# A change to a kernel

A Trainium2 kernel in raw Bass. Each change is traced through the code before it is run; then its result is given, and at the end why.

## The inputs

The reference program's inputs, by name, type and shape:

~~~text
L0_attn_x: float32 [4, 512, 128]
L0_attn_W_in: float32 [576, 128]
L0_attn_dw_weight: float32 [256, 4]
L0_attn_dw_bias: float32 [256]
L0_attn_W_bc: float32 [4096, 256]
L0_attn_W_out: float32 [128, 256]
L0_attn_skip: float32 [256]
L0_attn_A_log: float32 [32, 32]
L0_attn_dt_bias: float32 [32]
L0_ffn_w1_w: float32 [512, 128]
L0_ffn_w1_s: float32 [512]
L0_ffn_w2_w: float32 [512, 128]
L0_ffn_w2_s: float32 [512]
L0_ffn_h1_w: float32 [512, 512]
L0_ffn_h1_s: float32 [512]
L0_ffn_h2_w: float32 [512, 512]
L0_ffn_h2_s: float32 [512]
L0_ffn_w3_w: float32 [128, 512]
L0_ffn_w3_s: float32 [128]
L1_attn_norm_w: float32 [128]
L1_attn_Wq: float32 [128, 1024]
L1_attn_Wkv: float32 [128, 2048]
L1_attn_Wout: float32 [1024, 128]
L1_attn_Wg: float32 [128, 16]
L1_ffn_w1_w: float32 [512, 128]
L1_ffn_w1_s: float32 [512]
L1_ffn_w2_w: float32 [512, 128]
L1_ffn_w2_s: float32 [512]
L1_ffn_h1_w: float32 [512, 512]
L1_ffn_h1_s: float32 [512]
L1_ffn_h2_w: float32 [512, 512]
L1_ffn_h2_s: float32 [512]
L1_ffn_w3_w: float32 [128, 512]
L1_ffn_w3_s: float32 [128]
~~~

## The kernel

This version passes the check below. Parts that the changes do not touch are left out, as marked.

~~~python
from contextlib import ExitStack
import concourse.bass as bass
from concourse import mybir
F32 = mybir.dt.float32
ACT = mybir.ActivationFunctionType
ALU = mybir.AluOpType
AX = mybir.AxisListType
P = 128
B, T, D = 4, 512, 128
TOK = B * T
TILES = TOK // P
TPB = T // P
# ... lines 13 to 24 left out
HEADS, DHEAD = 16, 64
# ... lines 26 to 34 left out
        self.bank = [self.banks[:, i] for i in range(8)]
# ... lines 36 to 55 left out
def front(k, m, ins, scratch):
    nc = k.nc
    with ExitStack() as ctx:
# ... lines 59 to 65 left out
        mv = sb("mv", P, TILES, 2)
        std = sb("std", P, TILES)
        rstd = sb("rstd", P, TILES)
# ... lines 69 to 178 left out
        def _(dve):
# ... lines 180 to 206 left out
            for hf in range(2):
                dve.wait_ge(s["dk_ready"], hf + 1)
                raw = DKB[hf][:].rearrange("p (t c) -> p t c", c=PCOL)[:, :, 0:H]
                dve.tensor_tensor(dt[:, hf * 256:(hf + 1) * 256].rearrange("p (t h) -> p t h", h=H), raw,
                                  dtb[:].unsqueeze(1).broadcast_to([P, half, H]), ALU.add).then_inc(s["biased"], 1)
# ... lines 212 to 217 left out
            dve.scalar_tensor_tensor(out=fm, in0=kd, scalar=K_MAX, in1=dt, op0=ALU.mult,
                                     op1=ALU.mult).then_inc(s["fm"], 1)
            dve.reciprocal(rdt, dt).then_inc(s["rdt"], 1)
# ... lines 221 to 225 left out
            for f in range(2):
                dve.tensor_tensor(by_lane(0, f), by_token(dt, f), by_token(ex[:, 0], f), ALU.mult).then_inc(s["ab"], 1)
            dve.wait_ge(s["exF"], 2)
            for f in range(2):
                dve.tensor_tensor(by_lane(1, f), by_token(dt, f), by_token(ex[:, 1], f), ALU.mult).then_inc(s["ab"], 1)
# ... lines 231 to 238 left out
            for i in range(NBLK):
# ... lines 240 to 243 left out
                for q in range(STEPS):
# ... lines 245 to 247 left out
                    for n, a in enumerate(order):
                        if j > 0:
                            dve.wait_ge(rec, 4 * (j - 1) + 3 + n)
                        if a == 0:
                            dve.tensor_tensor(T2[:, n].rearrange("p c (h n) -> p c h n", n=N),
                                              BETA[:, :, j].unsqueeze(1).unsqueeze(3).broadcast_to([P, 2, G4, N]),
                                              entry(last, 0).rearrange("p c (h n) -> p c h n", n=N), ALU.mult).then_inc(rec, 1)
                        else:
                            dve.tensor_tensor(T2[:, n], C[:, i % 2, q].unsqueeze(1).broadcast_to([P, 2, HN]),
                                              entry(last, 1), ALU.mult).then_inc(rec, 1)
                    for n, a in enumerate(order):
                        dve.wait_ge(rec, 4 * j + 1 + n)
                        dve.tensor_tensor(entry(now, 1 - a), entry(last, 1 - a), T2[:, n], ALU.add).then_inc(rec, 1)
            dve.wait_ge(s["de_loaded"], 16 * HG)
            dve.wait_ge(s["abT_taken"], 2)
            dve.tensor_tensor(de[:, 1].rearrange("p (h n) -> p h n", n=N), de[:, 0].rearrange("p (h n) -> p h n", n=N),
                              feL[:].unsqueeze(2).broadcast_to([P, G4, N]), ALU.mult).then_inc(s["de"], 1)
# ... lines 265 to 267 left out
            for row in range(2):
                for pair in range(2):
                    e = end[:, 2 * row * HN:(2 * row + 2) * HN].rearrange("p (c q h n) -> p q h c n", c=2, q=2, h=2)
                    dd = de[:, row].rearrange("p (q h n) -> p q h n", q=2, h=2)[:, pair]
                    dve.tensor_tensor(phi[:, pair, row].rearrange("p (h c n) -> p h c n", h=2, c=2), e[:, pair],
                                      dd.unsqueeze(2).broadcast_to([P, 2, 2, N]), ALU.mult).then_inc(s["phi"], 1)
        @block.tensor
        def _(pe):
# ... lines 276 to 307 left out
            for n in range(2 * B):
                b, c = divmod(n, 2)
                if n < 2:
                    pe.wait_ge(s["value"], 2 * B - 1 + n)
# ... lines 312 to 314 left out
            for g in range(TILES // 2):
                if g < 2:
                    pe.wait_ge(s["gate"], 2 * B - 1 + g)
# ... lines 318 to 332 left out
            pe.wait_ge(s["pfT_taken"], B)
            flat = AB[:].rearrange("p h n -> p (h n)")
            for t in range(TILES + 1):
# ... lines 336 to 341 left out
                if t > 0:
                    for q in range(2):
                        pe.wait_ge(s["lng"], 2 * (t - 1) + q + 1)
                        if t > 1:
                            pe.wait_ge(s["D"], 2 * (t - 2) + q + 1)
                        pe.matmul(LGB[q][:], ones_le[:], lng[:, (t - 1) % 2, q * 512:(q + 1) * 512]).then_inc(s["LG"], 1)
            pe.wait_ge(s["wp_loaded"], 32)
            for e, q in enumerate(PREPARED):
                t = split(q)[0]
                if e < 2:
                    pe.wait_ge(s["D"], 2 * TILES - 1 + e)
# ... lines 353 to 362 left out
        def _(act):
            act.preload_act_table_set("sqrt_and_others")
            for hf in range(2):
                act.wait_ge(s["vare"], hf + 1)
                ts = slice(hf * TILES // 2, (hf + 1) * TILES // 2)
                act.activation(std[:, ts], std[:, ts], ACT.Sqrt).then_inc(s["std"], 1)
            act.preload_act_table_set("natural_log_exp_and_others")
            act.wait_ge(s["a_loaded"], 16 * (HG + 1))
            act.activation(A[:], A[:], ACT.Exp).then_inc(s["aexp"], 1)
            act.activation(alog[0:H, :], alog[0:H, :], ACT.Exp).then_inc(s["aexp"], 1)
# ... lines 373 to 379 left out
            for hf in range(2):
                act.activation(e2[:, 1, hf * 256:(hf + 1) * 256].rearrange("p (t h) -> p t h", h=H), raw[hf], ACT.Exp,
                               scale=-1.0).then_inc(s["exp2"], 1)
            act.activation(e2[:, 0], dt, ACT.Exp).then_inc(s["exp2"], 1)
            act.wait_ge(s["capped"], 1)
            act.activation(e2[:, 1], e2[:, 1], ACT.Ln, bias=1.0).then_inc(s["ln2"], 1)
            act.activation(e2[:, 0], e2[:, 0], ACT.Ln, bias=1.0).then_inc(s["ln2"], 1)
            act.wait_ge(s["ln2"], 1)
            act.activation(kd, e2[:, 1], ACT.Exp, scale=-1.0).then_inc(s["kd"], 1)
            act.wait_ge(s["fm"], 1)
            act.activation(lf, fm, ACT.Ln, bias=1.0).then_inc(s["lf"], 1)
            act.wait_ge(s["LF"], 1)
            act.activation(ex[:, 0], LPB[:], ACT.Exp).then_inc(s["exF"], 1)
            act.wait_ge(s["LF"], 2)
            act.activation(ex[:, 1], LFB[:], ACT.Exp, scale=-1.0).then_inc(s["exF"], 1)
            act.activation(ex[:, 2], LFB[:], ACT.Exp).then_inc(s["exF"], 1)
# ... lines 396 to 399 left out
            act.activation(exi, LPB[:], ACT.Exp, scale=-1.0).then_inc(s["exF"], 1)
            def value(n):
                b, c = divmod(n, 2)
                act.wait_ge(s["conv"], n + 1)
                act.activation(m["valueT"][:, c, b * T:(b + 1) * T], BGB[n % 2][:], ACT.Silu,
                               bias=db[:, c:c + 1]).then_inc(s["value"], 1)
# ... lines 406 to 415 left out
            def det_log(t):
                for q in range(2):
# ... lines 418 to 420 left out
                    act.activation(lng[:, t % 2, q * 512:(q + 1) * 512], GB[q][:], ACT.Ln).then_inc(s["lng"], 1)
            def det_exp(t):
                for q in range(2):
# ... lines 424 to 426 left out
                    act.activation(Dt[:, t % 2, q * 512:(q + 1) * 512], LGB[q][:], ACT.Exp, scale=-1.0).then_inc(s["D"], 1)
                act.wait_ge(s["D"], 2 * t + 2)
# ... lines 429 to 460 left out
        def _(pool):
# ... lines 462 to 473 left out
            for f in range(2):
                own = k.ident[0:PCOL, 0:PCOL].rearrange("p (z f i j) -> p z f j i", z=2, f=2, i=G4)[:, :, f]
                pool.tensor_tensor(emask[:, f * 16:(f + 1) * 16].rearrange("p (j i) -> p j i", i=G4), own[:, 0], own[:, 1],
                                   ALU.add).then_inc(s["em"], 1)
            pool.wait_ge(s["em"], 3)
            pool.wait_ge(s["aexp"], 2)
            pool.tensor_tensor(AB[:], alog[:].unsqueeze(1).broadcast_to([PCOL, H, N]),
                               emask[:].unsqueeze(2).broadcast_to([PCOL, H, N]), ALU.mult).then_inc(s["AB"], 1)
# ... lines 482 to 484 left out
            for tap in range(KC):
                pool.tensor_tensor(wk[:, tap], w_in[:, DI + PCOL:], dwb[:, :, tap], ALU.mult).then_inc(s["wk"], 1)
            def alpha(i):
                for q in range(STEPS):
# ... lines 489 to 492 left out
                    pool.tensor_tensor(C[:, i % 2, q].rearrange("p (h n) -> p h n", n=N),
                                       col.unsqueeze(2).broadcast_to([P, G4, N]),
                                       A[:].rearrange("p (h n) -> p h n", n=N), ALU.mult).then_inc(s["alpha"], 1)
# ... lines 496 to 507 left out
            pool.tensor_tensor(pf[:, :, 0:H], per_token(dt), per_token(dt), ALU.mult).then_inc(s["pf"], 1)
            pool.wait_ge(s["fm"], 1)
            pool.tensor_scalar(pf[:, :, H:PCOL], per_token(fm), 1.0, 1.0, ALU.add, ALU.mult).then_inc(s["pf"], 1)
            alpha(2)
            for f in range(2):
                pool.tensor_tensor(factor(0, f), by_head(rdt, f), by_head(exi, f), ALU.mult).then_inc(s["factors"], 1)
# ... lines 514 to 527 left out
        mm = pe.matmul(bank, m["valueT"][:, c, t * P:(t + 1) * P], w, start=(c == 0), stop=(c == 1))
    return mm
def mix(k, m, ins, scratch, weights):
    nc = k.nc
    EARLY = TILES - TPB
    UNITS = TILES * HG
    PAIRS = UNITS // 2
# ... lines 535 to 539 left out
    with ExitStack() as ctx:
# ... lines 541 to 567 left out
        std = sb("mx_std", P, EARLY)
        rstd = sb("mx_rstd", P, EARLY)
        eps = sb("mx_eps", P, 1)
        junk = sb("mx_junk", P, D)
        rows = m["gateT"][:, 0].rearrange("p (t d) -> p t d", d=D)
# ... lines 573 to 598 left out
        def _(sp):
            sp.dma_start(w_out[:], ins["w_out"].rearrange("(c p) d -> p c d", p=P)).then_inc(s["o_loaded"], 16)
            sp.dma_start(skip[:], ins["skip"].rearrange("(c p) -> p c", p=P), allow_slow_non_contiguous=True).then_inc(s["o_loaded"], 16)
            for n in range(PAIRS):
# ... lines 603 to 621 left out
        def _(pe):
# ... lines 623 to 656 left out
            def outputs(q):
# ... lines 658 to 665 left out
                for i in range(4):
                    row = slice(32 * i, 32 * i + 32)
                    mm = pe.matmul(YG[row, 0:2 * N + P], uz[:, t % 2, f, P * j + 32 * i:P * j + 32 * i + 32], bp[:, q // 2 % RB, :, q % 2, i],
                                   start=(j == 0), stop=(j == 3 and not carried(t)))
                if carried(t):
                    for i in range(4):
                        row = slice(32 * i, 32 * i + 32)
                        mm = pe.matmul(YG[row, 2 * N:2 * N + P], hz[:, f, P * j + 32 * i:P * j + 32 * i + 32], qk[:, q % RQ, 0, i // 2],
                                       start=False, stop=(j == 3))
                if j == 1:
                    for i in range(4):
                        row = slice(32 * i, 32 * i + 32)
                        mm = pe.matmul(YG[row, 2 * N:2 * N + P], own[:, f, row], m["valueT"][:, f, t * P:(t + 1) * P],
# ... lines 679 to 691 left out
            def project_out(t):
                pe.wait_ge(s["yg_done"], 2 * t + 2)
                for f in range(2):
                    mm = pe.matmul(TP[:, P:2 * P], yg[:, t % 2, f], w_out[:, f], start=(f == 0), stop=(f == 1))
                mm.then_inc(s["out"], 1)
# ... lines 697 to 705 left out
            for p in range(2 - LEAD, PAIRS + 2):
                if 0 <= p < PAIRS:
                    scores(2 * p)
                    scores(2 * p + 1)
                for u in range(2):
                    if 0 <= p + 1 < PAIRS:
                        turn_both(2 * p + 2 + u)
                    if 2 <= p + LEAD < PAIRS:
                        project(2 * (p + LEAD) + u)
                if p >= 3 and p % 2 == 1:
# ... lines 716 to 719 left out
                    if f == 1:
                        project_out(t)
                if 0 <= p < PAIRS:
# ... lines 723 to 725 left out
        def _(act):
# ... lines 727 to 738 left out
            def root(g):
# ... lines 740 to 742 left out
                act.activation(nr[:, g % 2], ss[:, g % 2], ACT.Sqrt).then_inc(s["root"], 1)
# ... lines 744 to 773 left out
            def moments(t):
                act.wait_ge(s["x"], t + 1)
                act.activation(junk[:], k.x[:, t], ACT.Copy, scale=-1.0 / D, accum_out=nmean[:, t:t + 1]).then_inc(s["mean"], 1)
                act.wait_ge(s["mean"], t + 1)
                act.activation(junk[:], k.x[:, t], ACT.Square, bias=nmean[:, t:t + 1],
                               accum_out=var[:, t:t + 1]).then_inc(s["var"], 1)
            def deviation(b):
                own = slice(b * TPB, (b + 1) * TPB)
                act.wait_ge(s["eps"], 1)
                act.wait_ge(s["var"], TPB * (b + 1))
                act.activation(std[:, own], var[:, own], ACT.Sqrt, scale=1.0 / D, bias=eps[:, 0:1]).then_inc(s["std"], 1)
# ... lines 785 to 795 left out
            for p in range(2 - LEAD, PAIRS + 2):
                if 0 <= p < PAIRS:
                    copy_scores(p)
                if 2 <= p + LEAD - 1 < PAIRS:
                    root(p + LEAD - 1)
                if 0 <= p + 1 < PAIRS:
# ... lines 802 to 813 left out
                if 2 <= p + LEAD < PAIRS:
                    square(p + LEAD)
                if 0 <= p < PAIRS and p % 2 == 1:
                    take(p // 2)
                b, i = divmod(p - 20, 16)
                if 0 <= b < B - 1:
# ... lines 820 to 824 left out
        def _(dve):
            def reduce(g):
# ... lines 827 to 829 left out
                dve.tensor_reduce(ss[:, g % 2].rearrange("p u a -> p (u a)"), sq[:].rearrange("p u (a n) -> p (u a) n", n=N),
                                  AX.X, ALU.add).then_inc(s["ss"], 1)
            def scale(g):
# ... lines 833 to 836 left out
                dve.scalar_tensor_tensor(out=rn[:, 0], in0=nr[:, b], scalar=NORM_EPS, in1=m["W"][:, t, hg:hg + 2],
                                         op0=ALU.add, op1=ALU.mult).then_inc(s["rn"], 1)
                dve.wait_ge(s["rn"], 2 * g + 1)
                dve.reciprocal(rn[:, 1], rn[:, 0]).then_inc(s["rn"], 1)
# ... lines 841 to 845 left out
                dve.tensor_tensor(bank, bank, rn[:, 1].rearrange("p u a -> p (u a)").unsqueeze(2).broadcast_to([P, 32, N]),
                                  ALU.mult).then_inc(s["scaled"], 1)
            def products(q):
# ... lines 849 to 856 left out
                dve.tensor_tensor(pp[:, q % 2].rearrange("p (a c) n -> p a c n", c=2),
                                  sc.unsqueeze(2).broadcast_to([P, 4, 2, HN]),
                                  rec[:, n % RL, q % 2].rearrange("p (a c) n -> p a c n", c=2), ALU.mult).then_inc(s["prod"], 1)
            def state(t, f):
                n = links(t, f)
                dve.wait_ge(s["ygc"], 2 * t + f + 1)
                if carried(t):
                    dve.wait_ge(s["hT"], links(t - 1, f) + 1)
                    dve.tensor_tensor(gs[:, f], ygc[:, f, 0:2 * N], hT[:, f, 0], ALU.add).then_inc(s["gs"], 1)
# ... lines 866 to 869 left out
                dve.tensor_tensor(tk[:, f], ent[:, linked.index(t), f].rearrange("p (r c) -> p r c", r=2),
                                  gs[:, f].unsqueeze(1).broadcast_to([P, 2, 2 * N]), ALU.mult).then_inc(s["tk"], 1)
# ... lines 872 to 875 left out
                dve.tensor_tensor(hT[:, f].rearrange("p a (r n) -> p a r n", r=2),
                                  tv[:, :, 0].unsqueeze(1).broadcast_to([P, 2, 2, N]),
                                  tv[:, :, 1].unsqueeze(1).broadcast_to([P, 2, 2, N]), ALU.add).then_inc(s["hT"], 1)
            def evacuate(t, f):
# ... lines 880 to 883 left out
                dve.tensor_tensor(yg[:, t % 2, f], ygc[:, f, 2 * N:], m["gateT"][:, f, tok], ALU.mult).then_inc(s["yg_done"], 1)
            def invert(b):
                own = slice(b * TPB, (b + 1) * TPB)
                dve.wait_ge(s["std"], b + 1)
                dve.reciprocal(rstd[:, own], std[:, own]).then_inc(s["rstd"], 1)
            dve.memset(hz[:], 0.0).then_inc(s["hz_clear"], 1)
            dve.memset(eps[:], LN_EPS).then_inc(s["eps"], 1)
            reduce(0)
            scale(0)
            for q in range(UNITS):
                products(q)
                g = q // 2 + 1
                if g < PAIRS:
                    if q % 2 == 0:
                        reduce(g)
                    else:
                        scale(g)
# ... lines 901 to 910 left out
        def _(pool):
# ... lines 912 to 919 left out
            def residual(t):
                pool.wait_ge(s["oc"], t + 1)
                pool.tensor_tensor(k.x[:, t], k.x[:, t], oc[:], ALU.add).then_inc(s["x"], 1)
            def normalise(t):
                pool.wait_ge(s["rstd"], t // TPB + 1)
                pool.wait_ge(s["yg_done"], 2 * t + 2)
                pool.tensor_scalar(rows[:, t], k.x[:, t], nmean[:, t:t + 1], rstd[:, t:t + 1], ALU.add,
                                   ALU.mult).then_inc(s["row"], 1)
# ... lines 928 to 933 left out
            def combine(q):
# ... lines 935 to 941 left out
                pool.tensor_tensor(cv, pr[:, 4:6].rearrange("p c (i n) -> p c i n", n=N),
                                   pr[:, 6:8].rearrange("p c (i n) -> p c i n", n=N), ALU.add).then_inc(s["ca"], 1)
                bv = bp[:, q // 2 % RB, 0, q % 2].rearrange("p i (c n) -> p c i n", c=2)
                pool.tensor_tensor(bv, pr[:, 1:3].rearrange("p c (i n) -> p c i n", n=N),
                                   pr[:, 3::-3].rearrange("p c (i n) -> p c i n", n=N), ALU.subtract).then_inc(s["bt"], 1)
                pool.wait_ge(s["ca"], q + 1)
                pool.tensor_tensor(cv, cv, dd[:, q // 2 % RL, q % 2].rearrange("p (i n) -> p i n", n=N).unsqueeze(1)
                                   .broadcast_to([P, 2, G4, N]), ALU.mult).then_inc(s["ct"], 1)
# ... lines 950 to 958 left out
            for p in range(-1, PAIRS):
                if p + 1 < PAIRS:
# ... lines 961 to 963 left out
                if p + 2 < PAIRS:
# ... lines 965 to 983 left out
def load_ffn(sp, m, ins, loaded):
# ... lines 985 to 991 left out
    sp.dma_start(w["s3"], ins["s3"].rearrange("(a d) -> a d", a=1).broadcast_to([P, D])).then_inc(loaded, 16)
def ffn(k, m, layer, attention_ins=None, out=None):
# ... lines 994 to 996 left out
    LAST = B - 1
    NEXT = 2 * TPB if attention_ins is not None else 0
# ... lines 999 to 1002 left out
    AFTER = {"up": ("gated", 1), "h1": ("gelu1", 2), "h2": ("gelu2", 2), "out": ("added", 2)}
# ... lines 1004 to 1006 left out
    with ExitStack() as ctx:
# ... lines 1008 to 1012 left out
        rows = m["gateT"][:, 0].rearrange("p (t d) -> p t d", d=D)
# ... lines 1014 to 1018 left out
        mv = sb(f"mv{tag}", P, TPB + NEXT, 2)
        std = sb(f"std{tag}", P, TPB + NEXT)
        rstd = sb(f"rstd{tag}", P, TPB + NEXT)
        s = {n: sem(f"{n}{tag}") for n in (
            "up", "silu", "gated", "h1", "gelu1", "h2", "gelu2", "out", "added", "w3", "stats", "mv", "vare", "std",
            "rstd", "row", "turned", "xnT", "nrow", "nturned", "nxT", "stored")}
        if NEXT:
            nw = sb("nw", P, 1)
            nrows = m["gateT"][:, 1].rearrange("p (t d) -> p t d", d=D)
# ... lines 1028 to 1033 left out
        def _(sp):
# ... lines 1035 to 1039 left out
            if out is not None:
                rows_out = out.rearrange("(t p) d -> p t d", p=P)
                for n in range(2 * B):
                    sp.wait_ge(s["added"], n + 1)
                    sp.dma_start(rows_out[:, 2 * n:2 * n + 2], k.x[:, 2 * n:2 * n + 2]).then_inc(s["stored"], 16)
                sp.wait_ge(s["stored"], 16 * 2 * B)
        @block.tensor
        def _(pe):
            def turn(b):
                if b >= 2:
                    pe.wait_ge(s["xnT"], b - 1)
                if b == LAST:
                    pe.wait_ge(s["row"], TPB)
                for t in range(TPB):
                    mm = pe.transpose(k.bank[6 + b % 2][:, t * P:(t + 1) * P], rows[:, b * TPB + t], k.ident[:])
                mm.then_inc(s["turned"], 1)
            def turn_next(b):
                pe.wait_ge(s["xnT"], B)
# ... lines 1058 to 1064 left out
            for i, (kind, blk, c) in enumerate(plan):
# ... lines 1066 to 1074 left out
                elif kind == "out":
                    pe.wait_ge(s["w3"], 1)
                    pe.wait_ge(s["gelu2"], KH * (blk + 1))
                    for t in range(TPB):
                        for q in range(KH):
                            mm = pe.matmul(bank[t // 2][:, t % 2 * D:(t % 2 + 1) * D], ha[:, blk % 2, q, t * P:(t + 1) * P],
# ... lines 1081 to 1100 left out
        def _(act):
            act.wait_ge(s["vare"], 1)
            act.activation(std[:, 0:TPB], std[:, 0:TPB], ACT.Sqrt).then_inc(s["std"], 1)
            act.wait_ge(loaded, FFN_LOADS)
            steps = 0
            for i, (kind, blk, c) in enumerate(plan):
                bank = banks_of(i)
                if kind == "up":
# ... lines 1109 to 1112 left out
                    act.activation(g[:, (steps - 1) % 2], bank[0][:], ACT.Silu, scale=s12[:, 0, c:c + 1]).then_inc(s["silu"], 1)
                elif kind in ("h1", "h2"):
                    dst, done = (hb, "gelu1") if kind == "h1" else (ha, "gelu2")
                    for n in range(2):
# ... lines 1117 to 1121 left out
                        scale = s12[:, 2 + int(kind == "h2"), c + n:c + n + 1]
                        act.activation(dst[:, blk % 2, c + n], bank[n][:], ACT.Gelu, scale=scale).then_inc(s[done], 1)
                if NEXT and (kind, blk, c) == ("h1", 2, 2):
                    act.wait_ge(s["vare"], 2)
                    act.activation(std[:, TPB:], std[:, TPB:], ACT.Sqrt).then_inc(s["std"], 1)
        @block.vector
        def _(dve):
# ... lines 1129 to 1131 left out
            def take_next(b):
                dve.wait_ge(s["nturned"], b + 1)
                dve.wait_ge(nw_loaded, 16)
                dve.tensor_scalar(nxT[:, b * T:(b + 1) * T], k.bank[6 + b % 2][:], nw[:, 0:1], None,
                                  ALU.mult).then_inc(s["nxT"], 1)
            def moments(tiles, first):
                for n, t in enumerate(tiles):
                    dve.bn_stats(stats[:, first + n], k.x[:, t]).then_inc(s["stats"], 1)
                for n, t in enumerate(tiles):
                    dve.wait_ge(s["stats"], first + n + 1)
                    dve.bn_aggr(mv[:, first + n], stats[:, first + n]).then_inc(s["mv"], 1)
                dve.wait_ge(s["mv"], first + len(tiles))
# ... lines 1144 to 1146 left out
            dve.tensor_scalar(std[:, 0:TPB], mv[:, 0:TPB, 1], LN_EPS, None, ALU.add).then_inc(s["vare"], 1)
# ... lines 1148 to 1150 left out
            for i, (kind, blk, c) in enumerate(plan):
                bank = banks_of(i)
                if kind == "up":
# ... lines 1154 to 1157 left out
                    dve.scalar_tensor_tensor(out=ha[:, blk % 2, c], in0=bank[1][:], scalar=s12[:, 1, c:c + 1],
                                             in1=g[:, (steps - 1) % 2], op0=ALU.mult, op1=ALU.mult).then_inc(s["gated"], 1)
                elif kind == "out":
                    for n in range(2):
                        dve.wait_ge(s["out"], 2 * blk + n + 1)
                        xv = k.x[:, blk * TPB + 2 * n:blk * TPB + 2 * n + 2]
                        dve.tensor_tensor(xv, xv, bank[n][:, 0:2 * D].rearrange("p (t d) -> p t d", d=D),
                                          ALU.add).then_inc(s["added"], 1)
                if (kind, blk, c) == ("up", 0, KH - 1):
                    take(2)
                if (kind, blk, c) == ("up", 1, KH - 1):
                    dve.wait_ge(s["std"], 1)
                    dve.reciprocal(rstd[:, 0:TPB], std[:, 0:TPB]).then_inc(s["rstd"], 1)
                    dve.wait_ge(s["rstd"], 1)
                    for n, t in enumerate(last):
                        dve.tensor_scalar(rows[:, t], k.x[:, t], mv[:, n, 0:1], rstd[:, n:n + 1], ALU.subtract,
                                          ALU.mult).then_inc(s["row"], 1)
                    take(3)
                if NEXT and (kind, blk, c) == ("up", 3, KH - 1):
                    dve.wait_ge(s["added"], 4)
                    moments(range(NEXT), TPB)
                    dve.tensor_scalar(std[:, TPB:], mv[:, TPB:, 1], 1.0 + RMS_EPS, RMS_EPS * LN_EPS, ALU.mult,
                                      ALU.add).then_inc(s["vare"], 1)
                    dve.wait_ge(s["std"], 2)
                    dve.reciprocal(rstd[:, TPB:], std[:, TPB:]).then_inc(s["rstd"], 1)
                    dve.wait_ge(s["rstd"], 2)
                    for t in range(NEXT):
                        dve.tensor_scalar(nrows[:, t], k.x[:, t], mv[:, TPB + t, 0:1], rstd[:, TPB + t:TPB + t + 1],
                                          ALU.subtract, ALU.mult).then_inc(s["nrow"], 1)
# ... lines 1187 to 1189 left out
        def _(pool):
            pool.wait_ge(loaded, FFN_LOADS)
            pool.tensor_tensor(w3, w3, s3.unsqueeze(1).broadcast_to([P, KH, D]), ALU.mult).then_inc(s["w3"], 1)
ATT_LOADS = 16 * 3
def attention_weights(m):
    flat = m["u"][:].rearrange("p t c -> p (t c)")
    return flat[:, 0:INNER], flat[:, INNER:3 * INNER], flat[:, 3 * INNER:].rearrange("p (c d) -> p c d", d=D)
def load_attention(sp, k, m, ins):
    wq, wkv, wo = attention_weights(m)
    sp.dma_start(wq, ins["wq"]).then_inc(k.att_loaded, 16)
    sp.dma_start(wkv, ins["wkv"]).then_inc(k.att_loaded, 16)
    sp.dma_start(wo, ins["wo"].rearrange("(c p) d -> p c d", p=P)).then_inc(k.att_loaded, 16)
def attention(k, m, ins, weights):
    ORDER = (3, 0, 2, 1)
    nc = k.nc
    PAIRS = HEADS // 2
    GROUPS = B * PAIRS
    UNITS = GROUPS * TPB
    COUPLES = UNITS // 2
    LAG = 2
# ... lines 1210 to 1216 stand in the diff
        sb, sem = tools(nc, ctx)
        xT = m["valueT"][:, 0]
        wq, wkv, wo = attention_weights(m)
        rows = m["gateT"][:, 1].rearrange("p (t d) -> p t d", d=D)
        frows = m["gateT"][:, 0].rearrange("p (t d) -> p t d", d=D)
        wg = sb("wg", P, HEADS)
        nw = sb("nwa", P, 1)
        stats = sb("at_stats", P, HALF, 6)
        mv = sb("at_mv", P, HALF, 2)
        std = sb("at_std", P, HALF)
        rstd = sb("at_rstd", P, HALF)
        nmean = sb("at_nmean", P, EARLY)
        fvar = sb("at_fvar", P, EARLY)
        frstd = sb("at_frstd", P, EARLY)
        eps = sb("at_eps", P, 1)
        junk = sb("at_junk", P, D)
# ... lines 1233 to 1237 left out
        nm = sb("nm", P, 4, 2)
        sm = sb("sm", P, 3, 2, 2)
        rs = sb("rs", P, 2, 2, 2)
        pr = sb("pr", P, RP, 2, T)
        prT = sb("prT", P, 2, 2, TPB, T)
        attT = sb("attT", P, RA, T)
        s = {n: sem("at_" + n) for n in (
            "loaded", "tri0", "tri", "g_ready", "gate", "v_ready", "v_taken", "q_ready", "q_taken", "k_ready", "k_taken",
            "s_ready", "masked", "neg", "exped", "rec", "scaled", "tr0", "tr1", "copied0", "copied1", "pv_ready",
            "taken", "o_ready", "added", "sg", "one", "stats", "mv", "vare", "std", "rstd", "row", "turned", "xT", "eps",
            "mean", "var", "fstd", "frstd", "frow")}
# ... lines 1249 to 1254 stand in the diff
        def v_done(b):
            return 2 * TPB * (b + 1)
        def chunk(j):
            return j % TPB, j // TPB * (INNER // 2)
        def out_tile(g):
            b, pair = divmod(g, PAIRS)
            return b >= 1 and 2 <= pair < 2 + TPB
        def outs_done(g):
            return sum(out_tile(i) for i in range(g))
        @block.sync
        def _(sp):
# ... lines 1266 to 1271 left out
        def _(pe):
            def value_chunk(b, j, bank):
                t, c = chunk(j)
                pe.matmul(bank, xT[:, (b * TPB + t) * P:(b * TPB + t + 1) * P],
                          wkv[:, INNER + c:INNER + c + INNER // 2]).then_inc(s["v_ready"], 1)
            def project_q(g):
                b, pair = divmod(g, PAIRS)
                pe.matmul(PJ[:], wq[:, pair * P:(pair + 1) * P], xT[:, b * T:(b + 1) * T]).then_inc(s["q_ready"], 1)
            def project_k(g):
                b, pair = divmod(g, PAIRS)
                pe.matmul(OB[:], wkv[:, pair * P:(pair + 1) * P], xT[:, b * T:(b + 1) * T]).then_inc(s["k_ready"], 1)
            def scores(n):
                g, it = n // TPB, tile_of(n)
                w = (it + 1) * P
# ... lines 1286 to 1294 stand in the diff
                    mm = pe.matmul(S[n % 2][:, h, 0:w], qT[lane, g % RQK, it * P:(it + 1) * P], kT[lane, g % RQK, 0:w])
                mm.then_inc(s["s_ready"], 1)
            def turn(n):
                for h in range(2):
                    pe.wait_ge(s["scaled"], 2 * n + h + 1)
                    if n > 0:
                        pe.wait_ge(copied[h], n)
                    for j in range(tile_of(n) + 1):
                        mm = pe.transpose(TR[h][:, j * P:(j + 1) * P], pr[:, n % RP, h, j * P:(j + 1) * P], k.ident[:])
                    mm.then_inc(tr[h], 1)
            def values(g):
                b, pair = divmod(g, PAIRS)
                pe.wait_ge(s["v_taken"], v_done(b))
                pe.wait_ge(s["k_taken"], min(g + 4, GROUPS))
                if g > 0:
                    pe.wait_ge(s["taken"], g)
                for h in range(2):
                    pe.wait_ge(copied[h], TPB * (g + 1))
                for j in range(TPB):
                    for h in range(2):
                        c0 = (2 * pair + h) * DHEAD
                        mm = pe.matmul(OB[64 * h:64 * h + 64, j * P:], v[:, b % 2, j, c0:c0 + DHEAD],
                                       prT[:, g % 2, h, j, j * P:], start=(j == 0), stop=(j == TPB - 1))
                mm.then_inc(s["pv_ready"], 1)
            def project_out(b, t, bank):
                pe.wait_ge(s["taken"], PAIRS * (b + 1))
                for c in range(PAIRS):
# ... lines 1322 to 1327 stand in the diff
                    tok = slice((half * HALF + t) * P, (half * HALF + t + 1) * P)
                    mm = pe.matmul(bank[:, t * HEADS:(t + 1) * HEADS], xT[:, tok], wg[:])
                mm.then_inc(s["g_ready"], 1)
            def turn_rows(b):
                pe.wait_ge(s["row"], TPB * (b - 1))
                for t in range(TPB):
                    mm = pe.transpose(TR[b % 2][:, t * P:(t + 1) * P], rows[:, b * TPB + t], k.ident[:])
# ... lines 1335 to 1351 stand in the diff
                if m < COUPLES:
# ... lines 1353 to 1360 stand in the diff
                    turn(2 * (m - LAG))
                if odd and g + 2 < GROUPS:
                    pe.wait_ge(s["q_taken"], g + 2)
                    pe.wait_ge(s["v_taken"], min(2 * TPB + g + 1, v_done(B - 1)))
                    if outs_done(g) > 0:
                        pe.wait_ge(s["added"], outs_done(g))
                    project_q(g + 2)
                if not odd and g >= 2:
                    values(g - 2)
                if LAG <= m < COUPLES + LAG:
                    turn(2 * (m - LAG) + 1)
                if not odd and b + 1 < B:
                    pe.wait_ge(s["q_taken"], g + 2)
                    if outs_done(g) > 0:
                        pe.wait_ge(s["added"], outs_done(g))
                    if g == 2:
                        pe.wait_ge(s["gate"], 2)
                    value_chunk(b + 1, pair, PJ[:])
                if odd and g + 2 < GROUPS:
                    pe.wait_ge(s["k_taken"], g + 2)
                    if g >= 2:
                        pe.wait_ge(s["taken"], g - 1)
                    if g == 0:
                        pe.wait_ge(s["gate"], 1)
                    project_k(g + 2)
                if m == 3:
                    pe.wait_ge(s["q_taken"], g + 3)
                    gates(1, PJ)
# ... lines 1389 to 1396 stand in the diff
                g, it = n // TPB, tile_of(n)
                if n % TPB == 0 and g >= 2:
                    act.wait_ge(s["pv_ready"], g - 1)
                act.wait_ge(tr[0], n + 1)
                act.copy(prT[:, g % 2, 0, 0:it + 1, it * P:(it + 1) * P],
                         TR[0][:, 0:(it + 1) * P].rearrange("p (j i) -> p j i", i=P)).then_inc(copied[0], 1)
            def exponentials(n):
                w = (tile_of(n) + 1) * P
                m = n // 2
                act.wait_ge(s["neg"], n + 1)
                if n >= RP:
                    act.wait_ge(tr[1], n - RP + 1)
                if m >= 3:
                    act.wait_ge(s["rec"], m - 2)
                for h in range(2):
                    act.activation(pr[:, n % RP, h, 0:w], S[n % 2][:, h, 0:w], ACT.Exp, bias=nm[:, n % 4, h:h + 1],
                                   accum_out=sm[:, m % 3, n % 2, h:h + 1]).then_inc(s["exped"], 1)
            def take_k(g):
# ... lines 1415 to 1417 left out
                act.copy(kT[:, g % RQK], OB[:]).then_inc(s["k_taken"], 1)
            def take_v(j, bank):
                t, c = chunk(j)
                act.wait_ge(s["v_ready"], j + 1)
                act.copy(v[:, 0, t, c:c + INNER // 2], bank).then_inc(s["v_taken"], 1)
            def take_q(g):
                act.wait_ge(s["q_ready"], g + 1)
                act.mul(qT[:, g % RQK], PJ[:], DHEAD ** -0.5).then_inc(s["q_taken"], 1)
            def take_gates(half, bank):
                own = sg[:, half * HALF:(half + 1) * HALF].rearrange("p t h -> p (t h)")
                act.wait_ge(s["g_ready"], half + 1)
                act.activation(own, bank[:, 0:HALF * HEADS], ACT.Exp, scale=-1.0).then_inc(s["gate"], 1)
            def moments(t):
                act.wait_ge(s["added"], t + 1)
                act.activation(junk[:], k.x[:, t], ACT.Copy, scale=-1.0 / D, accum_out=nmean[:, t:t + 1]).then_inc(s["mean"], 1)
# ... lines 1433 to 1456 stand in the diff
                    take_k(g + 2)
                if m == 3:
# ... lines 1459 to 1468 stand in the diff
                t, c = chunk(j)
                dve.wait_ge(s["v_ready"], 2 * TPB * b + j + 1)
                if b >= 2:
                    dve.wait_ge(s["pv_ready"], PAIRS * (b - 2) + PAIRS // 2 * (j // TPB + 1))
                dve.tensor_copy(v[:, b % 2, t, c:c + INNER // 2], bank).then_inc(s["v_taken"], 1)
            def take_q(g):
                if g >= RQK:
                    dve.wait_ge(s["s_ready"], TPB * (g - RQK + 1))
                dve.wait_ge(s["q_ready"], g + 1)
                dve.tensor_scalar(qT[:, g % RQK], PJ[:], DHEAD ** -0.5, None, ALU.mult).then_inc(s["q_taken"], 1)
            def maximum(n):
# ... lines 1480 to 1483 left out
                dve.tensor_tensor(diag, diag, tri[:].unsqueeze(1).broadcast_to([P, 2, P]), ALU.add).then_inc(s["masked"], 1)
                dve.wait_ge(s["masked"], n + 1)
                dve.tensor_reduce(nm[:, n % 4], S[n % 2][:, :, 0:w], AX.X, ALU.max, negate=True).then_inc(s["neg"], 1)
            def invert(m):
                dve.wait_ge(s["exped"], 4 * m + 4)
                if m >= 2:
                    dve.wait_ge(s["scaled"], 4 * (m - 1))
                dve.reciprocal(rs[:, m % 2], sm[:, m % 3]).then_inc(s["rec"], 1)
            def copy_turned(n):
# ... lines 1493 to 1496 left out
                dve.tensor_copy(prT[:, g % 2, 1, 0:it + 1, it * P:(it + 1) * P],
                                TR[1][:, 0:(it + 1) * P].rearrange("p (j i) -> p j i", i=P)).then_inc(copied[1], 1)
            def take_values(g):
                b, pair = divmod(g, PAIRS)
                dve.wait_ge(s["pv_ready"], g + 1)
                dve.tensor_copy(attT[:, g % RA], OB[:]).then_inc(s["taken"], 1)
            def add_out(b, t, bank):
                dve.wait_ge(s["o_ready"], TPB * b + t + 1)
                xv = k.x[:, TPB * b + t]
                dve.tensor_tensor(xv, xv, bank, ALU.add).then_inc(s["added"], 1)
            def take_rows(b):
                dve.wait_ge(s["turned"], b - 1)
                dve.tensor_scalar(xT[:, b * T:(b + 1) * T], TR[b % 2][:], nw[:, 0:1], None, ALU.mult).then_inc(s["xT"], 1)
            def finish_gates(half):
                own = sg[:, half * HALF:(half + 1) * HALF].rearrange("p t h -> p (t h)")
                dve.wait_ge(s["gate"], half + 1)
                dve.tensor_scalar(own, own, 1.0, None, ALU.add).then_inc(s["one"], 1)
                dve.wait_ge(s["one"], half + 1)
                dve.reciprocal(own, own).then_inc(s["sg"], 1)
            dve.memset(eps[:], LN_EPS).then_inc(s["eps"], 1)
            for n in range(HALF):
                dve.bn_stats(stats[:, n], k.x[:, HALF + n]).then_inc(s["stats"], 1)
            for n in range(HALF):
                dve.wait_ge(s["stats"], n + 1)
# ... lines 1521 to 1532 stand in the diff
                g, odd = divmod(m, 2)
                b, pair = divmod(g, PAIRS)
                if 1 <= m <= COUPLES:
                    invert(m - 1)
                if m < COUPLES:
                    maximum(2 * m)
                if LAG <= m < COUPLES + LAG:
                    copy_turned(2 * (m - LAG))
# ... lines 1541 to 1546 stand in the diff
                if odd and g + 2 < GROUPS:
                    take_q(g + 2)
                if not odd and g >= 2:
                    take_values(g - 2)
                if LAG <= m < COUPLES + LAG:
                    copy_turned(2 * (m - LAG) + 1)
                if not odd and b + 1 < B:
                    take_v(b + 1, pair, PJ[:])
                if m == 3:
# ... lines 1556 to 1566 stand in the diff
            pool.wait_ge(s["tri0"], 1)
            pool.affine_select(out=tri[:], in_=tri[:], compare_op=ALU.is_ge, fill=MASKED, base=0, pattern=[[-1, P]],
                               channel_multiplier=1).then_inc(s["tri"], 1)
            pool.wait_ge(s["sg"], 1)
            for n in range(UNITS):
                g, it = n // TPB, tile_of(n)
                b, pair = divmod(g, PAIRS)
                w = (it + 1) * P
                if n % 2 == 0:
                    pool.wait_ge(s["rec"], n // 2 + 1)
                if n == 2 * PAIRS * TPB:
                    pool.wait_ge(s["sg"], 2)
                for h in range(2):
                    row = pr[:, n % RP, h, 0:w]
                    hd = 2 * pair + h
                    pool.tensor_scalar(row, row, rs[:, n // 2 % 2, n % 2, h:h + 1], sg[:, TPB * b + it, hd:hd + 1],
                                       ALU.mult, ALU.mult).then_inc(s["scaled"], 1)
            pool.wait_ge(s["frstd"], 1)
            for t in range(EARLY):
                pool.tensor_scalar(frows[:, t], k.x[:, t], nmean[:, t:t + 1], fvar[:, t:t + 1], ALU.add,
                                   ALU.mult).then_inc(s["frow"], 1)
# ... lines 1588 to 1611 left out
def dump(k, m, out):
    nc = k.nc
    with ExitStack() as ctx:
# ... lines 1615 to 1618 left out
        def _(sp):
# ... lines 1620 to 1625 left out
            o = nc.dram_tensor("x1", [P, TILES, D], F32, kind="ExternalOutput").ap()
# ... lines 1627 to 1630 left out
def kernel(**inputs):
# ... lines 1632 to 1636 left out
    par = wi[2 * DI:].reshape(H, 2, D)
    w_in = np.concatenate([wi[:DI], par[:, 0], par[:, 1], wi[DI:2 * DI]], axis=0)
    arrays = {
        "x": i["L0_attn_x"].reshape(TOK, D),
# ... lines 1641 to 1648 left out
        "norm_w": i["L1_attn_norm_w"].reshape(D, 1),
        "wq": i["L1_attn_Wq"],
        "wkv": i["L1_attn_Wkv"],
        "wo": i["L1_attn_Wout"],
# ... lines 1653 to 1663 left out
    out = nc.dram_tensor("out_0", [TOK, D], F32, kind="ExternalOutput").ap()
    build(nc, aps, out, DEBUG)
    r = run(nc, [{"in_" + n: v for n, v in arrays.items()}], core_ids=[0])
    return r.results[0]["out_0"].reshape(B, T, D)
~~~

## The check

Each version is built for the chip and then run in the instruction-level simulator with its race detector on. The run must end, and the outputs must be finite and agree with the reference within bounds. A version can fail by a data race, a semaphore race, a deadlock, NaN or inf, wrong values, a read of memory that it has not written, or a refusal by the build. The simulator fills memory that was never written with NaN and refuses most reads of bytes that still belong to an earlier tile.

## Change 1, to the kernel above

~~~diff
--- before.py
+++ after.py
@@ -1210,7 +1210,7 @@
     RP = 2 * (LAG + 1)
     RQK = 3
     RA = PAIRS + TPB
-    LAST_SQRT = COUPLES - 2
+    LAST_ROOT = COUPLES - 2
     HALF = TILES // 2
     EARLY = TILES - TPB
     with ExitStack() as ctx:
@@ -1249,6 +1249,8 @@
         tr, copied = (s["tr0"], s["tr1"]), (s["copied0"], s["copied1"])
         S = [k.banks[:, 0:2], k.banks[:, 2:4]]
         TR, OB, PJ = (k.bank[4], k.bank[5]), k.bank[6], k.bank[7]
+        FIRST = (TR[0], TR[1], OB, PJ)
+        LAST_OUT = ((0, 1, 2), (3, 4), (5, 6))
         block = ctx.enter_context(nc.Block())
         def tile_of(n):
             return ORDER[n % TPB]
@@ -1286,9 +1288,7 @@
                 if n % TPB == 0:
                     pe.wait_ge(s["q_taken"], g + 1)
                     pe.wait_ge(s["k_taken"], g + 1)
-                if n < 2:
-                    pe.wait_ge(s["v_taken"], v_done(0))
-                else:
+                if n >= 2:
                     pe.wait_ge(s["exped"], 2 * n - 2)
                 for h in range(2):
                     lane = slice(64 * h, 64 * h + 64)
@@ -1322,6 +1322,13 @@
                     mm = pe.matmul(bank, attT[:, (PAIRS * b + c) % RA, t * P:(t + 1) * P], wo[:, c], start=(c == 0),
                                    stop=(c == PAIRS - 1))
                 mm.then_inc(s["o_ready"], 1)
+            def add_pair(c):
+                pe.wait_ge(s["taken"], PAIRS * (B - 1) + c + 1)
+                for t in range(TPB):
+                    mm = pe.matmul(PJ[:, t * D:(t + 1) * D], attT[:, (PAIRS * (B - 1) + c) % RA, t * P:(t + 1) * P], wo[:, c],
+                                   start=(c == 0 and t == 0), stop=(c == PAIRS - 1))
+                if c == PAIRS - 1:
+                    mm.then_inc(s["o_ready"], 1)
             def gates(half, bank):
                 pe.wait_ge(s["loaded"], 32)
                 for t in range(HALF):
@@ -1335,17 +1342,7 @@
                 mm.then_inc(s["turned"], 1)
             pe.wait_ge(k.att_loaded, ATT_LOADS)
             project_k(0)
-            for j in range(2 * TPB):
-                if j >= 4:
-                    pe.wait_ge(s["v_taken"], j - 3)
-                value_chunk(0, j, k.bank[j % 4][:])
             project_q(0)
-            pe.wait_ge(s["k_taken"], 1)
-            project_k(1)
-            pe.wait_ge(s["q_taken"], 1)
-            project_q(1)
-            pe.wait_ge(s["k_taken"], 2)
-            gates(0, OB)
             for m in range(COUPLES + LAG + 1):
                 g, odd = divmod(m, 2)
                 b, pair = divmod(g, PAIRS)
@@ -1353,8 +1350,25 @@
                     scores(2 * m)
                     scores(2 * m + 1)
                 if m == 0:
+                    for j in range(2 * TPB):
+                        if j >= 4:
+                            pe.wait_ge(s["v_taken"], j - 3)
+                        value_chunk(0, j, FIRST[j % 4][:])
+                if m == 1:
+                    pe.wait_ge(s["v_taken"], 2 * TPB - 1)
+                    project_k(1)
+                    pe.wait_ge(s["v_taken"], 2 * TPB)
+                    project_q(1)
+                    pe.wait_ge(s["k_taken"], 2)
+                    gates(0, OB)
                     turn_rows(2)
                     turn_rows(3)
+                if m == COUPLES:
+                    pe.wait_ge(s["q_taken"], GROUPS)
+                    pe.wait_ge(s["added"], outs_done(GROUPS))
+                if m >= COUPLES:
+                    for c in LAST_OUT[m - COUPLES]:
+                        add_pair(c)
                 if LAG <= m < COUPLES + LAG:
                     if m == LAG:
                         pe.wait_ge(s["xT"], 2)
@@ -1389,8 +1403,7 @@
                 if odd and m < COUPLES and out_tile(g):
                     pe.wait_ge(s["q_taken"], min(g + 3, GROUPS))
                     project_out(b - 1, pair - 2, PJ[:, 0:D])
-            for t in range(TPB):
-                project_out(B - 1, t, k.bank[t][:, 0:D])
+            add_pair(PAIRS - 1)
         @block.scalar
         def _(act):
             def copy_turned(n):
@@ -1433,24 +1446,32 @@
                 act.wait_ge(s["mean"], t + 1)
                 act.activation(junk[:], k.x[:, t], ACT.Square, bias=nmean[:, t:t + 1],
                                accum_out=fvar[:, t:t + 1]).then_inc(s["var"], 1)
+            act.preload_act_table_set("natural_log_exp_and_others")
             take_k(0)
-            for j in range(TPB):
-                take_v(j, k.bank[j][:])
+            take_q(0)
             act.wait_ge(s["vare"], 1)
-            act.activation(std[:], std[:], ACT.Sqrt).then_inc(s["std"], 1)
-            for j in range(TPB, 2 * TPB):
-                take_v(j, k.bank[j % 4][:])
-            take_q(0)
+            act.activation(std[:], std[:], ACT.Ln).then_inc(s["std"], 1)
+            act.wait_ge(s["std"], 1)
+            act.activation(rstd[:], std[:], ACT.Exp, scale=-0.5).then_inc(s["rstd"], 1)
+            for j in range(2):
+                take_v(j, FIRST[j][:])
+            exponentials(0)
+            for j in range(2, 4):
+                take_v(j, FIRST[j][:])
+            exponentials(1)
+            for j in range(4, 2 * TPB):
+                take_v(j, FIRST[j % 4][:])
             take_k(1)
             take_q(1)
-            take_gates(0, OB)
             for m in range(COUPLES + LAG):
                 g, odd = divmod(m, 2)
                 if m >= LAG:
                     copy_turned(2 * (m - LAG))
-                if m < COUPLES:
+                if 0 < m < COUPLES:
                     exponentials(2 * m)
                     exponentials(2 * m + 1)
+                if m == 1:
+                    take_gates(0, OB)
                 if m >= LAG:
                     copy_turned(2 * (m - LAG) + 1)
                 if odd and g + 2 < GROUPS:
@@ -1459,10 +1480,12 @@
                     take_gates(1, PJ)
                 if odd and m < COUPLES and out_tile(g - 1):
                     moments(outs_done(g - 1))
-                if m == LAST_SQRT:
+                if m == LAST_ROOT:
                     act.wait_ge(s["eps"], 1)
                     act.wait_ge(s["var"], EARLY)
-                    act.activation(frstd[:], fvar[:], ACT.Sqrt, scale=1.0 / D, bias=eps[:, 0:1]).then_inc(s["fstd"], 1)
+                    act.activation(frstd[:], fvar[:], ACT.Ln, scale=1.0 / D, bias=eps[:, 0:1]).then_inc(s["fstd"], 1)
+                    act.wait_ge(s["fstd"], 1)
+                    act.activation(fvar[:], frstd[:], ACT.Exp, scale=-0.5).then_inc(s["frstd"], 1)
         @block.vector
         def _(dve):
             def take_v(b, j, bank):
@@ -1521,12 +1544,6 @@
                 dve.bn_aggr(mv[:, n], stats[:, n]).then_inc(s["mv"], 1)
             dve.wait_ge(s["mv"], HALF)
             dve.tensor_scalar(std[:], mv[:, :, 1], 1.0 + RMS_EPS, RMS_EPS * LN_EPS, ALU.mult, ALU.add).then_inc(s["vare"], 1)
-            dve.wait_ge(s["std"], 1)
-            dve.reciprocal(rstd[:], std[:]).then_inc(s["rstd"], 1)
-            dve.wait_ge(s["rstd"], 1)
-            for n in range(HALF):
-                dve.tensor_scalar(rows[:, HALF + n], k.x[:, HALF + n], mv[:, n, 0:1], rstd[:, n:n + 1], ALU.subtract,
-                                  ALU.mult).then_inc(s["row"], 1)
             dve.wait_ge(s["tri"], 1)
             dve.wait_ge(s["loaded"], 32)
             for m in range(COUPLES + LAG + 1):
@@ -1541,6 +1558,11 @@
                 if m < COUPLES:
                     maximum(2 * m + 1)
                 if m == 0:
+                    dve.wait_ge(s["rstd"], 1)
+                    for n in range(HALF):
+                        dve.tensor_scalar(rows[:, HALF + n], k.x[:, HALF + n], mv[:, n, 0:1], rstd[:, n:n + 1], ALU.subtract,
+                                          ALU.mult).then_inc(s["row"], 1)
+                if m == 1:
                     finish_gates(0)
                     take_rows(2)
                     take_rows(3)
@@ -1556,11 +1578,9 @@
                     finish_gates(1)
                 if odd and m < COUPLES and out_tile(g):
                     add_out(b - 1, pair - 2, PJ[:, 0:D])
-                if m == COUPLES:
-                    dve.wait_ge(s["fstd"], 1)
-                    dve.reciprocal(fvar[:], frstd[:]).then_inc(s["frstd"], 1)
-            for t in range(TPB):
-                add_out(B - 1, t, k.bank[t][:, 0:D])
+            dve.wait_ge(s["o_ready"], TPB * (B - 1) + 1)
+            xv = k.x[:, TPB * (B - 1):TPB * B]
+            dve.tensor_tensor(xv, xv, PJ[:].rearrange("p (t d) -> p t d", d=D), ALU.add).then_inc(s["added"], 1)
         @block.gpsimd
         def _(pool):
             pool.memset(tri[:], 0.0).then_inc(s["tri0"], 1)
~~~

### Trace

1. The diff, in order.
 - `LAST_SQRT` becomes `LAST_ROOT`, still `COUPLES - 2`.
 - New `FIRST = (TR[0], TR[1], OB, PJ)` names banks 4 to 7. New `LAST_OUT` names seven output pairs.
 - `scores`: the wait on `v_taken` for n < 2 goes.
 - New `add_pair(c)` on the tensor engine: PJ, `attT`, semaphores `taken` and `o_ready`.
 - Prologue on the tensor engine: the eight value chunks, `project_k(1)`, `project_q(1)` and `gates(0, OB)` leave it. Only `project_k(0)` and `project_q(0)` stay.
 - Loop on the tensor engine: the value chunks go to m == 0. `project_k(1)`, `project_q(1)`, `gates(0, OB)` and `turn_rows` go to m == 1. `add_pair` enters from m == 64.
 - Tail on the tensor engine: four `project_out` calls become `add_pair(PAIRS - 1)`.
 - Scalar engine: a table preload, `take_q(0)` early, Ln/Exp roots into `rstd` and `fvar`, value copies interleaved with `exponentials(0)` and `exponentials(1)`, `take_gates(0, OB)` at m == 1.
 - Vector engine: the reciprocals go, the row normalisation moves to m == 0, `finish_gates(0)` and `take_rows` move to m == 1, and one final add replaces four.

2. Constants: B = 4, TPB = 4, PAIRS = 8, GROUPS = 32, UNITS = 128, COUPLES = 64, LAG = 2, RA = 12, HALF = 8, EARLY = 12. The loop on the tensor engine runs m = 0 to 66.

3. Names and indices. `m - COUPLES` takes 0, 1, 2, and `LAST_OUT` has three entries, so the index stays in range. `FIRST` is built after TR, OB and PJ. No SBUF tile is added. These close.

4. Prologue on the tensor engine. `project_k(0)` writes OB and raises `k_ready` to 1; `project_q(0)` writes PJ and raises `q_ready` to 1. The scalar engine runs `take_k(0)` and then `take_q(0)`, which waits `act.wait_ge(s["q_ready"], g + 1)`, that is 1. Afterwards `k_taken` = 1 and `q_taken` = 1.

5. Loop at m = 0: g = 0, odd = 0, b = 0, pair = 0. `scores(0)` has n % TPB == 0 and waits `q_taken` >= 1 and `k_taken` >= 1, both met. It writes banks 0 and 1, and `scores(1)` writes banks 2 and 3. The dropped wait on `v_taken` had kept value chunks in banks 0 to 3 away from the scores; those chunks now use banks 4 to 7.

6. Value chunks at m = 0. Could chunk 2 overwrite OB, or chunk 3 PJ, before the first key and query are copied out? `scores(0)` made the same engine wait on `k_taken` and `q_taken` of 1, which are incremented by the copies themselves. Chunks 4 to 7 wait `v_taken` >= 1 to 4, so each reuses a bank only after its copy. The Trainium skill's page on PSUM asks that PSUM be semaphore-guarded by bank, and these waits do that.

7. Does the scalar engine supply those `v_taken` increments? It first waits `vare` >= 1, which the vector engine raises before its loop. It then runs Ln into `std`, waits `std`, runs Exp into `rstd`, and copies chunks 0 and 1. `exponentials(0)` waits `neg` >= 1, from `maximum(0)` on the vector engine, which needs `scores(0)` plus loads already under way. Chunks 2 and 3, `exponentials(1)` and chunks 4 to 7 follow in the same way, so `v_taken` reaches 8. No cycle here.

8. The rest of iteration m = 0 on the tensor engine. The m == 1 block is skipped, as are both `turn` blocks (LAG is 2), the odd blocks and `values`. The next condition that holds is `if not odd and b + 1 < B:`, since b + 1 = 1 < 4. Its first line is `pe.wait_ge(s["q_taken"], g + 2)`, that is `q_taken` >= 2.

9. Question: who brings `q_taken` to 2? The increments come from `take_q` on the scalar engine (g = 0 and g = 1) and `take_q(g + 2)` on the vector engine.
 - The scalar `take_q(1)` waits `q_ready` >= 2.
 - The vector engine's first call is `take_q(2)` at m = 1, which waits `q_ready` >= 3.
 - `q_ready` is incremented only in `project_q`. The call for g = 1 now stands under `if m == 1:`, behind the wait of step 8 on the same engine. The next call, `project_q(2)`, is at m = 1 as well.
 So `q_ready` stays at 1 and `q_taken` at 1 while the tensor engine waits for 2.

10. Could another path issue `project_q(1)` earlier? The old prologue did, with `pe.wait_ge(s["q_taken"], 1)` ahead of it; the diff removes both lines. The text from `turn(2 * (m - LAG))` to `gates(1, PJ)` is printed in full and unchanged, so the wait keeps its value of g + 2. The tensor engine's block is one instruction stream, and an unmet wait holds what follows it. The cycle is: wait of 2 at m = 0, `take_q(1)`, `project_q(1)` at m = 1, wait of 2 at m = 0.

11. The other engines at that point. The scalar engine stands in `take_k(1)`, which needs `project_k(1)`, also at m == 1 (line 1415 on is left out, but its source OB cannot be filled). The vector engine finishes the rows at m = 0 and stops in `take_v(1, 0, PJ)`, waiting `v_ready` >= 9 while only 8 chunks exist. The gpsimd engine waits `sg` >= 1, which comes from `finish_gates(0)` at m = 1. Nothing moves again.

12. Could a race be met before the stall? `rstd` is written by the scalar engine and read by the vector engine after `dve.wait_ge(s["rstd"], 1)`. `std` goes from `vare` to Ln, and the Exp waits on `std`. The rows read `mv` after `dve.wait_ge(s["mv"], HALF)`. The exponentials read S only after `neg`. Nothing unordered is found among the instructions that execute.

13. Later places, briefly. In `add_pair`, only c = 0, t = 0 starts PJ. That clears the bank's written bits, so t = 1 to 3 of c = 0 overwrite their disjoint columns, which is the idiom that the Trainium skill's PSUM page allows. The waits on `taken` reach 32, and `attT` slots for groups 24 to 31 are 0 to 7. At m == 64, `q_taken` >= 32 and `added` >= 12 free PJ, and the final add waits `o_ready` >= 13, which is 12 earlier outputs plus one. The Ln/Exp pair with scale -0.5 gives the inverse root. These waits and the Ln/Exp pair close.

14. Weighing. A fault stands, and it holds on every schedule: at m = 0 the tensor engine waits for a second query copy whose projection it issues only at m = 1. The forecast is a deadlock early in the attention phase.

Verdict before the run: it deadlocks (chance of passing: 3 in 100).

### Result

The version deadlocked.

~~~text
DeadlockException: Deadlock detected!
simulate(): machine quiescent with 57 timeline(s) still parked — deadlock:
  core 0 I-11253: parked on SemWait { wait: SyncWait { sync_type: semaphore, id: 111, ant_name: Some("at_q_taken"), wait_mode: sem_ge_imm, wait_value: Some(2), wait_reg: None }, receive_overhead_ns: 29 }
  core 0 I-13748: parked on SemWait { wait: SyncWait { sync_type: semaphore, id: 112, ant_name: Some("at_k_ready"), wait_mode: sem_ge_imm, wait_value: Some(2), wait_reg: None }, receive_overhead_ns: 8 }
[cut]
~~~

## Why change 1 failed

Another version passed the same check. Against the failing version (the hunks that bear on the fault; one other is left out):

~~~diff
--- before.py
+++ after.py
@@ -1363,9 +1363,10 @@
                     gates(0, OB)
                     turn_rows(2)
                     turn_rows(3)
+                    pe.wait_ge(s["q_taken"], 2)
+                    value_chunk(1, 0, PJ[:])
                 if m == COUPLES:
-                    pe.wait_ge(s["q_taken"], GROUPS)
-                    pe.wait_ge(s["added"], outs_done(GROUPS))
+                    pe.wait_ge(s["exped"], 4 * COUPLES)
                 if m >= COUPLES:
                     for c in LAST_OUT[m - COUPLES]:
                         add_pair(c)
@@ -1383,7 +1384,7 @@
                     values(g - 2)
                 if LAG <= m < COUPLES + LAG:
                     turn(2 * (m - LAG) + 1)
-                if not odd and b + 1 < B:
+                if m > 0 and not odd and b + 1 < B:
                     pe.wait_ge(s["q_taken"], g + 2)
                     if outs_done(g) > 0:
                         pe.wait_ge(s["added"], outs_done(g))
@@ -1566,21 +1567,21 @@
                     finish_gates(0)
                     take_rows(2)
                     take_rows(3)
+                    take_v(1, 0, PJ[:])
                 if odd and g + 2 < GROUPS:
                     take_q(g + 2)
                 if not odd and g >= 2:
                     take_values(g - 2)
                 if LAG <= m < COUPLES + LAG:
                     copy_turned(2 * (m - LAG) + 1)
-                if not odd and b + 1 < B:
+                if m > 0 and not odd and b + 1 < B:
                     take_v(b + 1, pair, PJ[:])
                 if m == 3:
                     finish_gates(1)
                 if odd and m < COUPLES and out_tile(g):
                     add_out(b - 1, pair - 2, PJ[:, 0:D])
-            dve.wait_ge(s["o_ready"], TPB * (B - 1) + 1)
-            xv = k.x[:, TPB * (B - 1):TPB * B]
-            dve.tensor_tensor(xv, xv, PJ[:].rearrange("p (t d) -> p t d", d=D), ALU.add).then_inc(s["added"], 1)
+            for t in range(TPB):
+                add_out(B - 1, t, k.bank[t][:, 0:D])
         @block.gpsimd
         def _(pool):
             pool.memset(tri[:], 0.0).then_inc(s["tri0"], 1)
~~~

The tensor engine waits for an increment that its own later instruction must enable. At m = 0, `if not odd and b + 1 < B:` holds with g = 0, so it meets `pe.wait_ge(s["q_taken"], g + 2)`, a wait for 2. Only `take_q(0)` has run. The scalar engine's `take_q(1)` needs `q_ready` at 2, which `project_q(1)` raises, and the change moved that call under `if m == 1:`, behind the wait. The old prologue issued `project_q(1)` before the loop, so the same wait was met there.

The message shows I-11253 parked on `at_q_taken` with value 2, and I-13748 on `at_k_ready` with value 2. The second fits the scalar engine's `take_k(1)`, since `project_k(1)` is also at m == 1.

The repair adds `m > 0` to the condition on the tensor engine. It issues `value_chunk(1, 0, PJ[:])` at m == 1, after `project_q(1)`, `gates(0, OB)` and the row turns, behind `pe.wait_ge(s["q_taken"], 2)`. The vector engine's `take_v(1, 0, PJ[:])` moves to match. This breaks the cycle. The rule comes from the code: an unmet wait holds its queue. A chip would hang too; the skill's page on hangs lists unsatisfiable semaphore waits as a cause.

The trace in hindsight. The forecast was right, by the right cause: steps 8 and 9 decided it, and the message's value of 2 on `at_q_taken` confirms them. Step 11's scalar engine in `take_k(1)` agrees with the wait on `at_k_ready` for 2; its account of the vector and gpsimd engines is not in the printed part of the message, so it is likely only. Step 11 touched left-out lines of `take_k`, which the message now supports. Step 13's reading of `add_pair` in PJ is not run: the stall came first, and the passing version uses `k.bank[t][:, 0:D]` with four `add_out` calls instead, so the result settles nothing about the packed bank.

To carry over. When prologue work moves into a later loop trip, list every wait in the earlier trips of the same engine and check that its count can still be reached without the moved instructions.
